# A change to a kernel

A Trainium2 kernel in raw Bass. Each change is traced through the code before it is run; then its result is given, and at the end why.

## The inputs

The reference program's inputs, by name, type and shape:

~~~text
x: float32 [4, 512, 512]
cond_2048: float32 [4, 512]
fside_BxSx1_0: float32 [4, 512, 1]
L0_cond_ada_w: float32 [512, 3072]
L0_cond_ada_b: float32 [3072]
L0_cond_qkv_w: float32 [512, 6144]
L0_cond_qkv_b: float32 [6144]
L0_cond_out_w: float32 [2048, 512]
L0_cond_out_b: float32 [512]
L0_cond_ffn_w1: float32 [512, 2048]
L0_cond_ffn_b1: float32 [2048]
L0_cond_ffn_w2: float32 [2048, 512]
L0_cond_ffn_b2: float32 [512]
L1_cond_b: float32 [512]
L2_cond_coupling: float32 [512, 512]
L2_cond_bias: float32 [512]
~~~

## The kernel

This version passes the check below. Parts that the changes do not touch are left out, as marked.

~~~python
import concourse.bass as bass
from concourse import mybir
from contextlib import ExitStack
F32 = mybir.dt.float32
I32 = mybir.dt.int32
BF16 = mybir.dt.bfloat16
F32R = mybir.dt.float32r
ACT = mybir.ActivationFunctionType
ALU = mybir.AluOpType
AX = mybir.AxisListType
P = 128
B, T, D = 4, 512, 512
TC, DC = T // P, D // P
NTILE = B * TC
HEADS, DH = 16, 128
INNER = HEADS * DH
MLP = 2048
MC = MLP // P
QSCALE = DH ** -0.5
LN_EPS = 1e-6
# ... lines 21 to 27 stand in the diff
        self.nc, self.ends = nc, {}
        def sb(name, shape, dt=F32):
            tensor = ctx.enter_context(nc.sbuf_tensor(name, shape, dt))
            self.ends[name] = nc.sbuf_base
            return tensor
        self.tok = sb("tok", [P, NTILE, D])
        self.acc = sb("acc", [P, NTILE, D])
        self.feat = sb("feat", [P, DC, B, T])
        self.gate = sb("gate", [P, 2, B, D])
        self.work = sb("work", [P, 22400])
        self.ident = sb("ident", [P, P])
        self.sel = sb("sel", [B, B, P])
        self.condT = sb("condT", [P, DC, B])
        self.adaT = sb("adaT", [P, 4, DC, B])
        self.out_b = sb("out_b", [P, D])
        self.b2 = sb("b2", [P, D])
        self.vecT = sb("vecT", [P, VECS])
        self.b1T = self.vecT[:, 0:MC]
        self.emb_s = self.vecT[:, MC:MC + NTILE]
        self.convbT = self.vecT[:, 32:32 + DC]
        self.cbiasT = self.vecT[:, 36:36 + DC]
        self.qkv_bT = self.vecT[:, 40:40 + 3 * HEADS].rearrange("p (t h) -> p t h", t=3)
        self.stats = sb("stats", [P, NTILE, 6])
        self.mv = sb("mv", [P, NTILE, 2])
        self.rstd = sb("rstd", [P, 2, NTILE])
        self.small = sb("small", [P, 64])
        self.psum = [ctx.enter_context(nc.psum_tensor(f"bank{i}", [P, 512], F32)) for i in range(8)]
        self.const_ready = ctx.enter_context(nc.semaphore("const_ready"))
        self.vec_loaded = ctx.enter_context(nc.semaphore("vec_loaded"))
        self.vecT_ready = ctx.enter_context(nc.semaphore("vecT_ready"))
        self.x_reloaded = [ctx.enter_context(nc.semaphore(f"x_reloaded{b}")) for b in range(B)]
        self.w1_loaded = ctx.enter_context(nc.semaphore("w1_loaded"))
        self.coupling_loaded = ctx.enter_context(nc.semaphore("coupling_loaded"))
    def rounded(self, name, within, start, shape):
        n = 1
        for k in within.shape[1:]:
            n *= k
        first = self.ends[within.name] - 4 * (n - start)
        return self.nc.alloc_sbuf_tensor_at(name, [P] + shape, F32R, offset=first)
    def cut(self, start, shape):
        n = 1
        for s in shape:
            n *= s
        flat = self.work[:, start:start + n]
        if len(shape) == 1:
            return flat
        names = "abc"[:len(shape)]
        return flat.rearrange(f"p ({' '.join(names)}) -> p {' '.join(names)}",
                              **{k: v for k, v in zip(names, shape)})
def layernorm_engines(nc, ctx, mem, block_name, src, shift, norm, cond_ready):
    def sem(name):
        return ctx.enter_context(nc.semaphore(f"{block_name}_{name}"))
    stat, var_ready, std_ready, norm_ready, turned, act_out, dve_out = (
        sem(n) for n in ("stat", "var_ready", "std_ready", "norm_ready", "turned", "act_out", "dve_out"))
    bank = mem.psum[4:8]
    def dve(e, src_ready):
        for b in range(B):
# ... lines 85 to 92 left out
            e.tensor_scalar(mem.rstd[:, 0, b * TC:(b + 1) * TC], mem.mv[:, b * TC:(b + 1) * TC, 1],
                            LN_EPS, None, ALU.add).then_inc(var_ready, 1)
# ... lines 95 to 100 left out
            for n, t in enumerate(tiles):
                e.tensor_scalar(norm[:, b % 2, n], src[:, t], mem.mv[:, t, 0:1],
                                mem.rstd[:, 1, t:t + 1], ALU.subtract, ALU.mult).then_inc(norm_ready, 1)
            cond_ready(e)
            for c in (1, 3):
                e.wait_ge(turned, DC * b + c + 1)
                e.tensor_scalar(mem.feat[:, c, b], bank[c][:, :], mem.adaT[:, shift + 1, c, b:b + 1],
                                mem.adaT[:, shift, c, b:b + 1], ALU.mult, ALU.add).then_inc(dve_out, 1)
    def act(e):
        for b in range(B):
# ... lines 111 to 114 left out
            for c in (0, 2):
                e.wait_ge(turned, DC * b + c + 1)
                e.activation(mem.feat[:, c, b], bank[c][:, :], ACT.Identity,
                             bias=mem.adaT[:, shift, c, b:b + 1],
                             scale=mem.adaT[:, shift + 1, c, b:b + 1]).then_inc(act_out, 1)
    def pe(e):
        for b in range(B):
            e.wait_ge(norm_ready, TC * (b + 1))
            for c in range(DC):
                if b >= 1:
                    e.wait_ge(act_out if c % 2 == 0 else dve_out, 2 * (b - 1) + c // 2 + 1)
                for n in range(TC):
                    last = e.transpose(bank[c][:, n * P:(n + 1) * P], norm[:, b % 2, n, c * P:(c + 1) * P],
                                       mem.ident[:, :])
                last.then_inc(turned, 1)
    return dve, act, pe, turned, act_out, dve_out
def prepare(nc, mem, a):
# ... lines 132 to 135 left out
    ada_b, cond = rows[:, 0:6 * D], rows[:, 6 * D:7 * D]
    vec_rows = mem.cut(19456, [P])[0:VECS]
    with ExitStack() as ctx:
        def sem(name):
            return ctx.enter_context(nc.semaphore(name))
        x_loaded = [sem(f"x_loaded{b}") for b in range(B)]
        w_loaded = [sem(f"ada_w_loaded{n}") for n in range(6)]
        cond_loaded, adab_loaded, zeroed = sem("cond_loaded"), sem("adab_loaded"), sem("zeroed")
        rows_loaded, rows_turned = sem("rows_loaded"), sem("rows_turned")
        cond_turned, condT_ready = sem("cond_turned"), sem("condT_ready")
        ada_done, ada_ready, ada_turned, adaT_ready = (sem(n) for n in ("ada_done", "ada_ready", "ada_turned", "adaT_ready"))
        gate_done, gate_ready = sem("gate_done"), sem("gate_ready")
        turned_bank, bank = mem.psum[2], mem.psum
# ... lines 149 to 154 left out
        def _(e):
            e.dma_start(cond, a["cond"]).then_inc(cond_loaded, 16)
            e.dma_start(ada_b, a["ada_b"].rearrange("(o n) -> o n", o=1).broadcast_to((B, 6 * D))).then_inc(adab_loaded, 16)
            at = 0
            for name in ("ffn_b1", "fside", "conv_b", "bias", "qkv_b"):
# ... lines 160 to 170 left out
        def _(e):
# ... lines 172 to 174 left out
            e.affine_select(out=mem.ident[:, :], in_=mem.ident[:, :], compare_op=ALU.not_equal, fill=1.0,
                            base=0, pattern=[[-1, P]], channel_multiplier=1).then_inc(mem.const_ready, 1)
            e.affine_select(out=mem.sel[:, :, :], in_=mem.sel[:, :, :], compare_op=ALU.not_equal, fill=1.0,
                            base=0, pattern=[[-1, B], [0, P]], channel_multiplier=1).then_inc(mem.const_ready, 1)
        @block.scalar
        def _(e):
# ... lines 181 to 184 left out
            for k in range(2):
                for b in range(B):
                    e.wait_ge(gate_done, k * B + b + 1)
                    e.activation(mem.gate[:, k, b], bank[b % 2][:, :], ACT.Copy).then_inc(gate_ready, 1)
        @block.tensor
        def _(e):
            e.wait_ge(mem.const_ready, 2)
            e.wait_ge(cond_loaded, 16)
            for c in range(DC):
                last = e.transpose(turned_bank[:, c * B:(c + 1) * B], cond[:, c * P:(c + 1) * P], mem.ident[0:B, 0:B])
            last.then_inc(cond_turned, 1)
            e.wait_ge(rows_loaded, 80)
            e.transpose(bank[3][:, 256:256 + VECS], vec_rows, mem.ident[0:VECS, 0:VECS]).then_inc(rows_turned, 1)
            e.wait_ge(condT_ready, 1)
            for n in range(6):
# ... lines 200 to 202 left out
                for c in range(DC):
                    last = e.matmul(bank[n % 2][0:B, :], mem.condT[:, c], ada_w[:, c, n * D:(n + 1) * D],
                                    start=(c == 0), stop=(c == DC - 1))
                last.then_inc(ada_done, 1)
            e.wait_ge(ada_ready, 6)
            for i, part in enumerate(PARTS):
                for c in range(DC):
                    at = part * D + c * P
                    last = e.transpose(bank[3][:, (i * DC + c) * B:(i * DC + c + 1) * B], ada[:, at:at + P],
                                       mem.ident[0:B, 0:B])
            last.then_inc(ada_turned, 1)
            ln_pe(e)
            for k, part in enumerate((2, 5)):
                for b in range(B):
                    if k * B + b >= 2:
                        e.wait_ge(gate_ready, k * B + b - 1)
                    e.matmul(bank[b % 2][:, :], mem.sel[:, b, :], ada[:, part * D:(part + 1) * D],
                             start=True, stop=True).then_inc(gate_done, 1)
        @block.vector
        def _(e):
# ... lines 223 to 225 left out
            e.tensor_copy(mem.vecT[:, :], bank[3][:, 256:256 + VECS]).then_inc(mem.vecT_ready, 1)
            e.wait_ge(adab_loaded, 16)
            for n in range(6):
                e.wait_ge(ada_done, n + 1)
                e.tensor_tensor(ada[:, n * D:(n + 1) * D], bank[n % 2][0:B, :], ada_b[:, n * D:(n + 1) * D],
                                ALU.add).then_inc(ada_ready, 1)
            e.wait_ge(ada_turned, 1)
            for i in range(4):
                part = bank[3][:, i * DC * B:(i + 1) * DC * B]
                e.tensor_scalar(mem.adaT[:, i].rearrange("p c b -> p (c b)"), part, float(i % 2), None,
                                ALU.add).then_inc(adaT_ready, 1)
            ln_dve(e, lambda e, b: e.wait_ge(x_loaded[b], 16))
def attention(nc, mem, a):
# ... lines 239 to 252 left out
    q, k = parts("q", T), parts("k", T)
    v_raw = place(T)
    v = parts("v", TC * DH)
    probs = place(TC, T)
    probsT = parts("probsT", TC, T)
    oT = parts("oT", T)
# ... lines 259 to 268 left out
    feat_hi = mem.rounded("feat_hi", mem.tok, 0, [DC, B, T])
    feat_lo = mem.rounded("feat_lo", mem.feat, 0, [DC, B, T])
# ... lines 271 to 275 left out
    with ExitStack() as ctx:
        def sem(name):
            return ctx.enter_context(nc.semaphore(name))
        w_loaded = [sem(f"head_loaded{i}") for i in range(2)]
        scale_set, w_scaled, w_rounded = sem("scale_set"), sem("w_scaled"), sem("w_rounded")
        w_split = [sem(f"head_split{i}") for i in range(2)]
        feat_rounded, x_reloaded = sem("feat_rounded"), mem.x_reloaded
        feat_split = [sem(f"feat_split{b}") for b in range(B)]
        acc_done, bias_scaled, bias_ready = sem("acc_done"), sem("bias_scaled"), sem("bias_ready")
        qkv_done, qk_hi, qkv_ready = sem("qkv_done"), sem("qk_hi"), sem("qkv_ready")
        score_done, max_ready, exp_ready, inv_ready = (
            sem(n) for n in ("score_done", "max_ready", "exp_ready", "inv_ready"))
        v_turned, v_hi, v_ready, p_turned, pT_hi, pT_ready = (
            sem(n) for n in ("v_turned", "v_hi", "v_ready", "p_turned", "pT_hi", "pT_ready"))
        o_done, oT_hi, oT_ready, proj_done = sem("o_done"), sem("oT_hi"), sem("oT_ready"), sem("proj_done")
        bank_qkv, bank_s, bank_o = mem.psum[0:2], mem.psum[2:4], mem.psum[6:8]
        turned_bank = [mem.psum[5], mem.psum[4]] + bank_s
# ... lines 293 to 319 left out
        def _(e):
            def split(i, count, g):
                e.wait_ge(w_loaded[i], 64 * (g + 1))
                wq = w_raw[i].rearrange("p (k t d) -> p k t d", k=DC, t=3)[:, :, 0]
                e.tensor_tensor(wq, wq, scale, ALU.mult).then_inc(w_scaled, 1)
                e.wait_ge(w_scaled, count + 1)
                e.tensor_tensor(w_hi[i][:, :], w_raw[i], ones, ALU.mult).then_inc(w_rounded, 1)
                e.tensor_tensor(ow_hi[i][:, :], ow_raw[i], ones[:, 0:D], ALU.mult).then_inc(w_rounded, 1)
                e.wait_ge(w_rounded, 2 * count + 2)
                e.tensor_tensor(w_lo[i][:, :], w_raw[i], w_hi[i][:, :], ALU.subtract).then_inc(w_split[i], 1)
                e.tensor_tensor(ow_lo[i][:, :], ow_raw[i], ow_hi[i][:, :], ALU.subtract).then_inc(w_split[i], 1)
# ... lines 331 to 334 left out
            for b in (2, 3):
                e.wait_ge(feat_rounded, b + 1)
                e.tensor_tensor(feat_lo[:, :, b], mem.feat[:, :, b], feat_hi[:, :, b], ALU.subtract).then_inc(feat_split[b], 1)
# ... lines 338 to 345 left out
        def pe_qkv(e, g, u, first):
# ... lines 347 to 349 left out
            if first and u < B:
                e.wait_ge(feat_split[b], 1)
            for t in range(3):
                m = n + t
                if not (first and m < 2):
                    e.wait_ge(qkv_ready, 3 * UNITS * g + m - 1)
                for c in range(DC):
                    last = pe_three(e, bank_qkv[m % 2][:, :], (chunk(w_hi[i], c, t), chunk(w_lo[i], c, t)),
                                    (feat_hi[:, c, b], feat_lo[:, c, b]), c == 0, c == DC - 1)
                last.then_inc(qkv_done, 1)
        def pe_project(e, g, u, t, first):
            i, U, m = (u // B) % 2, UNITS * g + u, 5 * u + 1 + t
            if t == 0:
                e.wait_ge(oT_ready, U + 1)
                if not first:
                    e.wait_ge(acc_done, TC * U)
            elif t >= 2:
                e.wait_ge(acc_done, TC * U + t - 1)
            tile = slice(t * P, (t + 1) * P)
            pe_three(e, bank_o[m % 2][:, :], (oT[0][:, tile], oT[1][:, tile]), (ow_hi[i][:, :], ow_lo[i][:, :]),
                     True, True).then_inc(proj_done, 1)
        def pe_pair(e, g, first=False, final=False):
            for u in range(UNITS):
                start = first and u == 0
                U = UNITS * g + u
                if start:
                    pe_qkv(e, g, 0, first)
                e.wait_ge(qkv_ready, 3 * U + 2)
                for t in range(TC):
                    if not (start and t < 2):
                        e.wait_ge(exp_ready, TC * U + t - 1)
                    tile = slice(t * P, (t + 1) * P)
                    pe_three(e, bank_s[t % 2][:, :], (q[0][:, tile], q[1][:, tile]), (k[0][:, :], k[1][:, :]), True, True).then_inc(score_done, 1)
                    if t == 1:
# ... lines 384 to 386 left out
                        for s in range(TC):
                            last = e.transpose(turned_bank[1][:, s * P:(s + 1) * P], v_raw[:, s * P:(s + 1) * P], mem.ident[:, :])
                        last.then_inc(v_turned, 1)
                    if t % 2 == 1 and not start:
                        for n in (t - 1, t):
                            pe_project(e, g, u - 1, n, first and u == 1)
                if not (final and u == UNITS - 1):
                    pe_qkv(e, g, u + 1, first)
                e.wait_ge(exp_ready, TC * U + TC)
                for s in range(TC):
                    if s == 1:
                        e.wait_ge(v_ready, U + 1)
                    for t in range(TC):
                        last = e.transpose(turned_bank[s][:, t * P:(t + 1) * P], probs[:, t, s * P:(s + 1) * P],
                                           mem.ident[:, :])
                    last.then_inc(p_turned, 1)
                if not start:
                    e.wait_ge(acc_done, TC * U - 1)
                for s in range(TC):
                    e.wait_ge(pT_ready, TC * U + s + 1)
                    keys = slice(s * DH, (s + 1) * DH)
                    last = pe_three(e, bank_o[(5 * u) % 2][:, :], (v[0][:, keys], v[1][:, keys]),
                                    (probsT[0][:, s], probsT[1][:, s]), s == 0, s == TC - 1)
                last.then_inc(o_done, 1)
# ... lines 411 to 414 left out
        def _(e):
            pe_pair(e, 0, first=True)
# ... lines 417 to 419 left out
        def act_qkv(e, g, u):
# ... lines 421 to 423 left out
            for t in range(2):
                e.wait_ge(qkv_done, 3 * U + t + 1)
                e.activation((q, k)[t][0][:, :], bank_qkv[(3 * u + t) % 2][:, :], ACT.Identity,
                             bias=pair_bias[:, t, i:i + 1]).then_inc(qk_hi, 1)
            e.wait_ge(qkv_done, 3 * U + 3)
            e.wait_ge(qkv_ready, 3 * U + 2)
            e.activation(v_raw, bank_qkv[(3 * u + 2) % 2][:, :], ACT.Identity,
                         bias=pair_bias[:, 2, i:i + 1]).then_inc(qkv_ready, 1)
        def act_pair(e, g, first=False, final=False):
            for u in range(UNITS):
                U = UNITS * g + u
                start = first and u == 0
                if start:
                    act_qkv(e, g, 0)
                for t in range(TC):
                    e.wait_ge(max_ready, TC * U + t + 1)
                    if t == 0 and not start:
                        e.wait_ge(p_turned, TC * U)
                        if not (first and u == 1):
                            e.wait_ge(inv_ready, U - 1)
                    e.activation(probs[:, t], bank_s[t % 2][:, :], ACT.Exp, bias=nmax[:, t:t + 1],
# ... lines 445 to 459 left out
        def _(e):
# ... lines 461 to 463 left out
            act_pair(e, 0, first=True)
# ... lines 465 to 467 left out
        def dve_rest(e, out, bank, hi):
            return e.tensor_tensor(out, bank[:, :], hi, ALU.subtract)
        def dve_qk(e, g, u):
            i, U = (u // B) % 2, UNITS * g + u
            for t in range(2):
                e.wait_ge(qk_hi, 2 * U + t + 1)
                hi, lo = (q, k)[t]
                e.scalar_tensor_tensor(out=lo[:, :], in0=bank_qkv[(3 * u + t) % 2][:, :], scalar=pair_bias[:, t, i:i + 1],
                                       in1=hi[:, :], op0=ALU.add, op1=ALU.subtract).then_inc(qkv_ready, 1)
                if t == 0:
                    e.wait_ge(qkv_ready, 3 * U + 1)
        def dve_bias(e, i, head):
            e.tensor_scalar(pair_bias[:, :, i:i + 1], mem.qkv_bT[:, :, bass.ds(head, 1)], 0.0, None, ALU.add).then_inc(bias_ready, 1)
        def dve_project(e, g, u, tiles, first):
            b, U = u % B, UNITS * g + u
            for t in tiles:
                e.wait_ge(proj_done, TC * U + t + 1)
                tile = mem.acc[:, b * TC + t]
                e.scalar_tensor_tensor(out=tile, in0=bank_o[(5 * u + 1 + t) % 2][:, :], scalar=rinv[:, t:t + 1],
                                       in1=mem.out_b[:, :] if first and u < B else tile,
                                       op0=ALU.mult, op1=ALU.add).then_inc(acc_done, 1)
        def dve_pair(e, g, first=False, final=False):
            for u in range(UNITS):
                U = UNITS * g + u
                start = first and u == 0
                if start:
                    dve_qk(e, g, 0)
                for t in range(TC):
# ... lines 496 to 499 left out
                    if t % 2 == 1 and not start:
                        dve_project(e, g, u - 1, (t - 1, t), first)
# ... lines 502 to 506 left out
                if u == 0:
                    if not first:
                        e.wait_ge(qkv_ready, 3 * U)
                        dve_bias(e, 1, 2 * g + 1)
                elif u == B and not final:
# ... lines 512 to 514 left out
                dve_rest(e, v[1][:, :], turned_bank[1], v[0][:, :]).then_inc(v_ready, 1)
# ... lines 516 to 522 left out
            if final:
                dve_project(e, g, UNITS - 1, range(TC), first)
        @block.vector
        def _(e):
            for b in (0, 1):
                e.wait_ge(feat_rounded, b + 1)
                e.tensor_tensor(feat_lo[:, :, b], mem.feat[:, :, b], feat_hi[:, :, b], ALU.subtract).then_inc(feat_split[b], 1)
            e.tensor_scalar(mem.qkv_bT[:, 0], mem.qkv_bT[:, 0], QSCALE, None, ALU.mult).then_inc(bias_scaled, 1)
# ... lines 531 to 535 left out
            dve_pair(e, 0, first=True)
# ... lines 537 to 539 left out
def feed_forward(nc, mem, a):
    w1 = mem.cut(13952, [DC, MLP])
    w2 = mem.cut(0, [MC, D])
    hT = [mem.cut(8192 + i * T, [T]) for i in range(2)]
    norm = mem.work[:, 9216:9216 + 2 * TC * D].rearrange("p (r t d) -> p r t d", r=2, t=TC)
    ffn = [mem.cut(9216 + i * D, [D]) for i in range(TC)]
    with ExitStack() as ctx:
        def sem(name):
            return ctx.enter_context(nc.semaphore(name))
        w2_loaded, gated, resid = sem("w2_loaded"), sem("gated"), sem("resid")
        h_done, hT_ready, y_done, y_out, gated_ffn, x_added = (
            sem(n) for n in ("h_done", "hT_ready", "y_done", "y_out", "gated_ffn", "x_added"))
        ffn_added = sem("ffn_added")
        ln_dve, ln_act, ln_pe, turned, act_out, dve_out = layernorm_engines(nc, ctx, mem, "ln2", mem.acc, 2, norm, lambda e: None)
        bank_h, bank_y = mem.psum[0:2], mem.psum[4:8]
# ... lines 555 to 559 left out
        def _(e):
            for t in range(NTILE):
                e.wait_ge(resid, t + 1)
                e.tensor_tensor(mem.tok[:, t], mem.tok[:, t], mem.acc[:, t], ALU.add).then_inc(x_added, 1)
        @block.tensor
        def _(e):
# ... lines 566 to 570 left out
            def batch(b):
                def hidden(m):
                    if m >= 2:
                        e.wait_ge(hT_ready, MC * b + m - 1)
                    for c in range(DC):
                        last = e.matmul(bank_h[m % 2][:, :], w1[:, c, m * P:(m + 1) * P],
                                        mem.feat[:, c, bass.ds(b, 1)].rearrange("p o t -> p (o t)"),
                                        start=(c == 0), stop=(c == DC - 1))
                    last.then_inc(h_done, 1)
                hidden(0)
                for m in range(MC):
# ... lines 582 to 584 left out
                    for t in range(TC):
                        if m == 0 and t == 0 and not isinstance(b, int):
                            e.wait_ge(y_out, TC * b)
                        last = e.matmul(bank_y[t][:, :], hT[m % 2][:, t * P:(t + 1) * P], w2[:, m],
                                        start=(m == 0), stop=(m == MC - 1))
                    last.then_inc(y_done, 1)
# ... lines 591 to 594 left out
        def _(e):
            ln_act(e)
            e.preload_act_table(ACT.Gelu)
            with e.Fori(0, B) as b:
                for m in range(MC):
# ... lines 600 to 602 left out
                    e.activation(hT[m % 2], bank_h[m % 2][:, :], ACT.Gelu, bias=mem.b1T[:, m:m + 1]).then_inc(hT_ready, 1)
        @block.vector
        def _(e):
            def gate_residual(e, b):
                for t in range(b * TC, (b + 1) * TC):
                    e.tensor_tensor(mem.acc[:, t], mem.acc[:, t], mem.gate[:, 0, b], ALU.mult).then_inc(gated, 1)
                e.wait_ge(mem.x_reloaded[b], 16)
                for t in range(b * TC, (b + 1) * TC):
                    e.wait_ge(gated, t + 1)
                    e.tensor_tensor(mem.acc[:, t], mem.acc[:, t], mem.tok[:, t], ALU.add).then_inc(resid, 1)
# ... lines 613 to 616 left out
            def batch(b):
# ... lines 618 to 620 left out
                for t in range(TC):
                    e.tensor_tensor(ffn[t], bank_y[t][:, :], mem.b2[:, :], ALU.add).then_inc(y_out, 1)
                gate = mem.gate[:, 1, bass.ds(b, 1)].rearrange("p o d -> p (o d)")
                for t in range(TC):
                    e.wait_ge(y_out, TC * b + t + 1)
                    e.tensor_tensor(ffn[t], ffn[t], gate, ALU.mult).then_inc(gated_ffn, 1)
                for t in range(TC):
                    e.wait_ge(gated_ffn, TC * b + t + 1)
                    tile = mem.tok[:, bass.ds(TC * b + t, 1)].rearrange("p o d -> p (o d)")
                    e.tensor_tensor(tile, tile, ffn[t], ALU.add).then_inc(ffn_added, 1)
# ... lines 631 to 633 left out
def convolution(nc, mem, a):
    coupling = mem.cut(0, [DC, D])
    couplingT = mem.cut(2048, [DC, D])
    with ExitStack() as ctx:
        def sem(name):
            return ctx.enter_context(nc.semaphore(name))
        turned, copied, tap, tap1 = sem("x_turned"), sem("x_copied"), sem("tap"), sem("tap_first")
        c_turned = sem("coupling_turned")
        bank = mem.psum[0:4]
# ... lines 643 to 645 left out
            e.dma_start(coupling, a["coupling"].rearrange("(c p) n -> p c n", p=P)).then_inc(mem.coupling_loaded, 16)
        @block.tensor
        def _(e):
            n = 0
            for b in range(B):
                for c in range(DC):
                    if n >= 4:
                        e.wait_ge(tap, n - 3)
                    for t in range(TC):
                        last = e.transpose(bank[n % 4][:, t * P:(t + 1) * P], mem.tok[:, b * TC + t, c * P:(c + 1) * P],
                                           mem.ident[:, :])
                    last.then_inc(turned, 1)
                    n += 1
            e.wait_ge(mem.coupling_loaded, 16)
            for c in range(DC):
                for r in range(DC):
                    last = e.transpose(mem.psum[4 + c][:, r * P:(r + 1) * P], coupling[:, r, c * P:(c + 1) * P],
                                       mem.ident[:, :])
                last.then_inc(c_turned, 1)
        @block.scalar
        def _(e):
            for n in range(B * DC):
                b, c = n // DC, n % DC
                e.wait_ge(turned, n + 1)
                e.activation(mem.feat[:, c, b], bank[n % 4][:, :], ACT.Identity,
                             bias=mem.convbT[:, c:c + 1]).then_inc(copied, 1)
            for c in range(DC):
                e.wait_ge(c_turned, c + 1)
                e.activation(couplingT[:, c], mem.psum[4 + c][:, :], ACT.Copy).then_inc(copied, 1)
        @block.vector
        def _(e):
            for n in range(B * DC):
                b, c = n // DC, n % DC
                x = bank[n % 4]
                e.wait_ge(copied, n + 1)
                for back in range(B):
                    if back:
                        e.wait_ge(tap1, n * (B - 1) + back)
                    out = mem.feat[:, c, b, back:]
                    e.scalar_tensor_tensor(out=out, in0=x[:, 0:T - back], scalar=mem.condT[:, c, B - 1 - back:B - back],
                                           in1=out, op0=ALU.mult, op1=ALU.add).then_inc(tap if back == B - 1 else tap1, 1)
def coupled_scan(nc, mem, a):
    N = DC * B
    QT = P // 4
    couplingT = mem.cut(2048, [DC, D])
    at = [4096]
    def state(n=N):
        at[0] += n
        return mem.cut(at[0] - n, [n])
    q, q2, q3, q4, q_new = (state() for _ in range(5))
    p, p2, p3, p4, p_new = (state() for _ in range(5))
    v = [state() for _ in range(4)]
    dq = [state() for _ in range(3)]
# ... lines 699 to 706 stand in the diff
    Q, PP = [q, q2, q3, q4], [p, p2, p3, p4]
# ... lines 708 to 757 stand in the diff
                    if i == 3:
                        e.wait_ge(v_ready, 4 * t + 4)
# ... lines 760 to 780 stand in the diff
                return x[:, :, bass.ds(t, 1)].rearrange("p n o -> p (n o)")
            def step(t, first=False, last=False):
                before = 0 if first else OPS * t - 1
                done = {}
                count = [0]
                def signal(name, instruction):
                    count[0] += 1
                    done[name] = count[0]
# ... lines 789 to 855 stand in the diff
    def place(*shape):
        n = 1
        for k in shape:
            n *= k
        at[0] += n
        return mem.cut(at[0] - n, list(shape))
    ones, before = place(P), place(P)
    eq, rank, one_row = place(NTILE, D), place(2, D), place(D)
    nmax, rsum, rinv = place(NTILE), place(NTILE), place(NTILE)
    count, bit_value, left = (place(B) for _ in range(3))
    candidate, found, bit, taken, next_bit = (place(B).bitcast(I32) for _ in range(5))
    ones16 = place(P).bitcast(BF16)[:, 0:P]
    unused = [place(D) for _ in range(B)]
    mask = [mem.cut(2 * P + b * TC * D // 2, [TC * D // 2]).bitcast(BF16) for b in range(B)]
    row_count, row_before, offset = place(NTILE), place(NTILE), place(NTILE)
    emb_t = mem.gate[:, 0]
    with ExitStack() as ctx:
        def sem(name):
            return ctx.enter_context(nc.semaphore(name))
        emb_loaded, const, turned, copied, max_ready, exp_ready, inv_ready, soft, prod, adj_ready = (
            sem(n) for n in ("emb_loaded", "topk_const", "x4_turned", "x4_copied", "row_max", "row_exp", "row_inv",
                             "row_soft", "adj_product", "adj_ready"))
        mask_ready, summed, counted, chosen = sem("mask_ready"), sem("summed"), sem("counted"), sem("chosen")
        tie, tie_sum, ranked, picked, masked, stored = (
            sem(n) for n in ("tie", "tie_sum", "ranked", "picked", "masked", "stored"))
        bank = mem.psum[0:4]
        block = ctx.enter_context(nc.Block())
        BITS = 31
        STEPS = BITS + 2
        @block.sync
        def _(e):
            for b in range(B):
                e.dma_start(emb_t[:, b], a["cond"][b:b + 1].broadcast_to((P, D))).then_inc(emb_loaded, 16)
            y = a["out"].rearrange("b (t p) d -> b p t d", p=P)
            for b in range(B):
                e.wait_ge(masked, TC * (b + 1))
                e.dma_start(y[b], mem.tok[:, b * TC:(b + 1) * TC]).then_inc(stored, 16)
            e.wait_ge(stored, 16 * B)
        @block.gpsimd
        def _(e):
            e.memset(ones, 1.0).then_inc(const, 1)
            e.memset(ones16, 1.0).then_inc(const, 1)
            e.memset(before, 1.0).then_inc(const, 1)
            e.wait_ge(const, 3)
            e.affine_select(out=before, in_=before, compare_op=ALU.is_gt, fill=0.0, base=0,
                            pattern=[[1, P]], channel_multiplier=-1).then_inc(const, 1)
            for n in range(NTILE):
                t = n % TC
                e.wait_ge(prod, n + 1)
                diag = mem.acc[:, n, t * P:(t + 1) * P]
                e.affine_select(out=diag, in_=diag, compare_op=ALU.not_equal, fill=-3.0e38, base=0,
                                pattern=[[-1, P]], channel_multiplier=1).then_inc(adj_ready, 1)
            for n in range(NTILE):
                e.wait_ge(picked, n + 1)
                e.tensor_tensor(mem.tok[:, n], mem.tok[:, n], eq[:, n], ALU.add).then_inc(masked, 1)
        @block.tensor
        def _(e):
            for n in range(NTILE):
# ... lines 914 to 916 left out
                for c in range(DC):
                    last = e.transpose(bank[n % 4][:, c * P:(c + 1) * P], mem.feat[:, c, b, t * P:(t + 1) * P],
                                       mem.ident[:, :])
                last.then_inc(turned, 1)
            e.wait_ge(const, 4)
            def sum_masks(step, first=False):
                for b in range(B):
                    if not first:
                        e.wait_ge(counted, B * (step - 1) + b + 1)
                    e.wait_ge(mask_ready, B * step + b + 1)
                    for t in range(TC):
                        last = e.matmul(mem.psum[b][:, :], ones16, mask[b][:, t * D:(t + 1) * D],
                                        start=(t == 0), stop=(t == TC - 1))
                    last.then_inc(summed, 1)
            sum_masks(0, first=True)
            with e.Fori(1, STEPS) as step:
                sum_masks(step)
            e.wait_ge(tie, TC - 1)
            e.matmul(mem.psum[5][:, 0:NTILE], before, row_count, start=True, stop=False)
            e.matmul(mem.psum[5][:, 0:NTILE], ones, row_before, start=False, stop=True).then_inc(tie_sum, 1)
        @block.scalar
        def _(e):
            e.preload_act_table(ACT.Exp)
            for n in range(NTILE + 1):
                if n < NTILE:
                    e.wait_ge(turned, n + 1)
                    e.activation(mem.tok[:, n], bank[n % 4][:, :], ACT.Copy).then_inc(copied, 1)
                if n >= 1:
                    e.wait_ge(max_ready, n)
                    e.activation(mem.acc[:, n - 1], mem.tok[:, n - 1], ACT.Exp, bias=nmax[:, n - 1:n],
                                 accum_out=rsum[:, n - 1:n]).then_inc(exp_ready, 1)
            with e.Fori(0, STEPS) as step:
                for b in range(B):
                    e.wait_ge(summed, B * step + b + 1)
                    e.activation(unused[b], mem.psum[b][:, :], ACT.Copy, accum_out=count[:, b:b + 1]).then_inc(counted, 1)
        @block.vector
        def _(e):
            e.wait_ge(emb_loaded, 16 * B)
            def weigh(n):
# ... lines 956 to 959 left out
                e.tensor_scalar(mem.acc[:, n], mem.acc[:, n], rinv[:, n:n + 1], T ** -0.5, ALU.mult, ALU.mult).then_inc(soft, 1)
                e.wait_ge(soft, n + 1)
                e.scalar_tensor_tensor(out=mem.acc[:, n], in0=emb_t[:, b], scalar=mem.emb_s[:, n:n + 1],
                                       in1=mem.acc[:, n], op0=ALU.mult, op1=ALU.mult).then_inc(prod, 1)
# ... lines 964 to 987 left out
            chain(e.tensor_scalar(found, count, float(TOPK), -1.0, ALU.is_lt, ALU.mult))
# ... lines 989 to 993 left out
            with e.Fori(1, BITS) as k:
                done = [0]
                def link(instruction):
                    instruction.then_inc(chosen, 1)
                    done[0] += 1
                def need(n):
                    e.wait_ge(chosen, CHAIN * k + (head - CHAIN) + n)
                link(e.tensor_scalar(bit, bit, 1, None, ALU.logical_shift_right))
                need(1)
                for g in range(2):
                    pair = slice(2 * g, 2 * g + 2)
                    link(e.tensor_tensor(next_bit[:, pair], found[:, pair], bit[:, pair], ALU.bitwise_xor))
                for g in range(2):
                    pair = slice(2 * g, 2 * g + 2)
                    e.wait_ge(counted, B * k + 2 * g + 2)
                    link(e.scalar_tensor_tensor(out=taken[:, pair], in0=count[:, pair], scalar=float(TOPK),
                                                in1=bit_value[:, pair], op0=ALU.is_ge, op1=ALU.mult))
                    need(done[0])
                    link(e.tensor_tensor(candidate[:, pair], next_bit[:, pair], taken[:, pair], ALU.bitwise_xor))
                    link(e.tensor_tensor(found[:, pair], found[:, pair], taken[:, pair], ALU.bitwise_xor))
                    if g == 1:
                        link(e.tensor_scalar(bit_value, bit_value, 0.5, None, ALU.mult))
                        need(done[0])
                    else:
                        need(done[0] - 1)
                    compare_candidate(g)
                assert done[0] == CHAIN
            steps[0] = head + CHAIN * (BITS - 1)
            e.wait_ge(counted, B * (BITS + 1))
            chain(e.scalar_tensor_tensor(out=taken, in0=count, scalar=float(TOPK), in1=bit_value,
                                         op0=ALU.is_ge, op1=ALU.mult))
# ... lines 1025 to 1028 left out
            e.wait_ge(counted, B * STEPS)
            chain(e.tensor_scalar(left, count, -1.0, float(TOPK), ALU.mult, ALU.add))
            for n in range(NTILE):
                b = n // TC
                last = e.tensor_scalar(eq[:, n], mem.acc[:, n], threshold[:, b:b + 1], None, ALU.is_equal, ALU.add,
                                       accum_out=row_count[:, n:n + 1])
            chain(last)
            rows, sums = (r.rearrange("p (b t) -> p t b", b=B) for r in (row_count, row_before))
            chain(e.memset(sums[:, 0], 0.0))
            for t in range(1, TC):
                e.tensor_tensor(sums[:, t], sums[:, t - 1], rows[:, t - 1], ALU.add).then_inc(tie, 1)
                e.wait_ge(tie, t)
            e.wait_ge(tie_sum, 1)
            chain(e.tensor_copy(offset, mem.psum[5][:, 0:NTILE]))
            for n in range(NTILE):
                b = n // TC
                e.tensor_tensor_scan(rank[:, n % 2], one_row, eq[:, n], offset[:, n:n + 1], ALU.mult, ALU.add).then_inc(ranked, 1)
                e.wait_ge(ranked, 2 * n + 1)
                e.scalar_tensor_tensor(out=eq[:, n], in0=rank[:, n % 2], scalar=left[:, b:b + 1], in1=eq[:, n],
                                       op0=ALU.is_le, op1=ALU.mult).then_inc(ranked, 1)
                e.wait_ge(ranked, 2 * n + 2)
                e.scalar_tensor_tensor(out=eq[:, n], in0=mem.acc[:, n], scalar=threshold[:, b:b + 1], in1=eq[:, n],
                                       op0=ALU.is_gt, op1=ALU.add).then_inc(picked, 1)
INPUTS = {"x": "x", "cond": "cond_2048", "fside": "fside_BxSx1_0", "ada_w": "L0_cond_ada_w", "ada_b": "L0_cond_ada_b",
          "qkv_w": "L0_cond_qkv_w", "qkv_b": "L0_cond_qkv_b", "out_w": "L0_cond_out_w", "out_b": "L0_cond_out_b",
          "ffn_w1": "L0_cond_ffn_w1", "ffn_b1": "L0_cond_ffn_b1", "ffn_w2": "L0_cond_ffn_w2", "ffn_b2": "L0_cond_ffn_b2",
          "conv_b": "L1_cond_b", "coupling": "L2_cond_coupling", "bias": "L2_cond_bias"}
def program(nc, a):
    with ExitStack() as ctx:
        mem = Memory(nc, ctx)
# ... lines 1059 to 1064 left out
def kernel(**inputs):
# ... lines 1066 to 1074 left out
    a["out"] = nc.dram_tensor("out", (B, T, D), F32, kind="ExternalOutput").ap()
# ... lines 1076 to 1078 left out
~~~

## The check

Each version is built for the chip and then run in the instruction-level simulator with its race detector on. The run must end, and the outputs must be finite and agree with the reference within bounds. A version can fail by a data race, a semaphore race, a deadlock, NaN or inf, wrong values, a read of memory that it has not written, or a refusal by the build. The simulator fills memory that was never written with NaN and refuses most reads of bytes that still belong to an earlier tile.

## Change 1, to the kernel above

~~~diff
--- before.py
+++ after.py
@@ -21,7 +21,7 @@
 TOPK = 5120
 H_STEP, EPSILON, ALPHA, BETA, CLAMP = 0.01, 0.08, 0.7, 0.8, 20.0
 P_SHIFT = ALPHA / BETA
-KEEP_WARM = 8
+KEEP_WARM = 4
 VECS = MC + NTILE + 2 * DC + 3 * HEADS
 class Memory:
     def __init__(self, nc, ctx):
@@ -699,8 +699,9 @@
     square, cubic, drive, bias, dq_sum, v_mid, v_ends, v_sum, lessp0, lessp, lead_dq = (
         state() for _ in range(11))
     lead, base, partial = ([state() for _ in range(2)] for _ in range(3))
-    tanh_q = state()
-    back = [state(P) for _ in range(2)]
+    tanh_q = [state() for _ in range(2)]
+    back = [state(P // 2) for _ in range(2)]
+    HALF = [slice(h * N // 2, (h + 1) * N // 2) for h in range(2)]
     idle = mem.cut(at[0], [P]).bitcast(BF16)[:, 0:P]
     x = mem.feat[:, :, :, :].rearrange("p c b t -> p (c b) t")
     C = [H_STEP / 2, H_STEP / 2, H_STEP, H_STEP / 6]
@@ -708,50 +709,57 @@
     with ExitStack() as ctx:
         def sem(name):
             return ctx.enter_context(nc.semaphore(name))
-        set_up, vec, q_ready, q_clipped, v_ready, p_ready, square_ready, lessp_ready = (
-            sem(n) for n in ("scan_set_up", "vec", "q_ready", "q_clipped", "v_ready", "p_ready", "square_ready",
-                             "lessp_ready"))
+        set_up, vec, q_ready, q_clipped, v_ready, p_ready, lessp_ready = (
+            sem(n) for n in ("scan_set_up", "vec", "q_ready", "q_clipped", "v_ready", "p_ready", "lessp_ready"))
         tanh_ready, m_ready, dq_ready, v_mid_ready, v_ends_ready = (
             sem(n) for n in ("tanh_ready", "m_ready", "dq_ready", "v_mid_ready", "v_ends_ready"))
         STEPS = 6
         assert (T - 2) % STEPS == 0
+        bank = [mem.psum[0:2], mem.psum[2:4]]
         block = ctx.enter_context(nc.Block())
         @block.scalar
         def _(e):
             e.preload_act_table(ACT.Tanh)
             with e.Fori(0, T) as t:
                 for i in range(4):
-                    e.wait_ge(q_ready, 4 * t + i + 1)
-                    e.activation(tanh_q, Q[i] if i else q_new, ACT.Tanh).then_inc(tanh_ready, 1)
+                    for h in range(2):
+                        e.wait_ge(q_ready, 8 * t + 2 * i + h + 1)
+                        e.activation(tanh_q[i % 2][:, HALF[h]], (Q[i] if i else q_new)[:, HALF[h]],
+                                     ACT.Tanh).then_inc(tanh_ready, 1)
         @block.tensor
         def _(e):
-            e.wait_ge(set_up, 4 + B)
+            e.wait_ge(set_up, 6 + B)
+            def share(i, half, chunks):
+                for c in chunks:
+                    for j in range(4):
+                        cols = couplingT[:, c].rearrange("p (s j k) -> p j s k", s=DC, j=4)[:, j, 2 * half:2 * half + 2]
+                        last = e.matmul(bank[i % 2][half][QT * j:QT * j + B, 0:P // 2],
+                                        tanh_q[i % 2][:, B * c:B * c + B], cols,
+                                        start=(c == 0), stop=(c == DC - 1), tile_position=(0, QT * j))
+                return last
             with e.Fori(0, T) as t:
                 for i in range(4):
-                    e.wait_ge(tanh_ready, 4 * t + i + 1)
-                    for c in range(DC):
-                        for j in range(4):
-                            cols = couplingT[:, c].rearrange("p (s j k) -> p j s k", s=DC, j=4)[:, j]
-                            last = e.matmul(mem.psum[i % 2][QT * j:QT * j + B, 0:P], tanh_q[:, B * c:B * c + B], cols,
-                                            start=(c == 0), stop=(c == DC - 1), tile_position=(0, QT * j))
-                    last.then_inc(m_ready, 1)
+                    e.wait_ge(tanh_ready, 8 * t + 2 * i + 1)
+                    share(i, 0, (0, 1))
+                    share(i, 1, (0,))
+                    e.wait_ge(tanh_ready, 8 * t + 2 * i + 2)
+                    share(i, 0, (2, 3)).then_inc(m_ready, 1)
+                    share(i, 1, (1, 2, 3)).then_inc(m_ready, 1)
                     for _ in range(KEEP_WARM):
-                        e.matmul(mem.psum[2][:, 0:P], idle, idle, start=True, stop=True)
+                        e.matmul(mem.psum[4][:, 0:P], idle, idle, start=True, stop=True)
         @block.gpsimd
         def _(e):
-            e.wait_ge(set_up, 5 + B)
+            e.wait_ge(set_up, 7 + B)
             with e.Fori(0, T) as t:
                 for i in range(4):
-                    if i == 0:
-                        e.wait_ge(q_clipped, t + 1)
-                    else:
-                        e.wait_ge(q_ready, 4 * t + i + 1)
-                    e.tensor_tensor(square, Q[i], Q[i], ALU.mult).then_inc(square_ready, 1)
+                    if i > 0:
+                        e.wait_ge(q_ready, 8 * t + 2 * i + 2)
+                        if i == 1:
+                            e.wait_ge(q_clipped, t + 1)
+                        e.tensor_tensor(dq[i - 1], Q[i], q, ALU.subtract).then_inc(dq_ready, 1)
                     if i < 3:
                         e.wait_ge(p_ready, 3 * t + i + 1)
                         e.tensor_tensor(lessp, drive, PP[i + 1], ALU.subtract).then_inc(lessp_ready, 1)
-                    if i > 0:
-                        e.tensor_tensor(dq[i - 1], Q[i], q, ALU.subtract).then_inc(dq_ready, 1)
                     if i == 2:
                         e.wait_ge(v_ready, 4 * t + 3)
                         e.tensor_tensor(v_mid, v[1], v[2], ALU.add).then_inc(v_mid_ready, 1)
@@ -760,21 +768,21 @@
                         e.tensor_tensor(v_ends, v[0], v[3], ALU.add).then_inc(v_ends_ready, 1)
         @block.vector
         def _(e):
-            e.memset(mem.psum[0][:, 0:P], 0.0).then_inc(set_up, 1)
-            e.memset(mem.psum[1][:, 0:P], 0.0).then_inc(set_up, 1)
+            for n in range(4):
+                e.memset(mem.psum[n][:, 0:P // 2], 0.0).then_inc(set_up, 1)
             e.memset(idle, 0.0).then_inc(set_up, 1)
             cond = mem.condT[:, :, :].rearrange("p c b -> p (c b)")
             e.tensor_scalar(p, cond, -P_SHIFT, None, ALU.add).then_inc(set_up, 1)
             for b in range(B):
                 e.tensor_scalar(bias.rearrange("p (c b) -> p c b", b=B)[:, :, b], mem.cbiasT, -P_SHIFT, None,
                                 ALU.add).then_inc(set_up, 1)
-            e.wait_ge(set_up, 4 + B)
-            e.tensor_copy(q_new, cond).then_inc(q_ready, 1)
+            e.wait_ge(set_up, 6 + B)
+            e.tensor_copy(q_new, cond).then_inc(q_ready, 2)
             e.tensor_tensor(drive, x[:, :, 0], bias, ALU.add).then_inc(set_up, 1)
             e.tensor_copy(q, cond).then_inc(q_clipped, 1)
-            e.wait_ge(set_up, 5 + B)
+            e.wait_ge(set_up, 7 + B)
             e.wait_ge(q_clipped, 1)
-            OPS = 29
+            OPS = 37
             def fma(out, in0, scalar, in1, op1=ALU.add):
                 return e.scalar_tensor_tensor(out=out, in0=in0, scalar=scalar, in1=in1, op0=ALU.mult, op1=op1)
             def x_at(t):
@@ -789,67 +797,90 @@
                     instruction.then_inc(vec, 1)
                 def need(*names):
                     e.wait_ge(vec, before + max(done[n] for n in names))
+                def half(i, h, beside):
+                    e.wait_ge(m_ready, 8 * t + 2 * i + h + 1)
+                    signal("back", e.transpose(back[h], bank[i % 2][h][:, 0:P // 2]))
+                    back_at = done["back"]
+                    beside()
+                    done["back"] = back_at
+                    need("back", "base")
+                    coupled = back[h].rearrange("p (c r) -> p c r", c=DC // 2)[:, :, 0:B]
+                    to = Q[i + 1] if i < 3 else q_new
+                    fma(to[:, HALF[h]].rearrange("p (c b) -> p c b", b=B), coupled, C[i],
+                        base[i % 2][:, HALF[h]].rearrange("p (c b) -> p c b", b=B)).then_inc(q_ready, 1)
+                def nothing():
+                    pass
                 for i in range(4):
                     qi, pi, c, even = Q[i], PP[i], C[i], i % 2
-                    fma(v[i], pi, -BETA, qi).then_inc(v_ready, 1)
+                    def p_stage():
+                        e.wait_ge(v_ready, 4 * t + i + 1)
+                        fma(PP[i + 1], v[i], c * EPSILON, p).then_inc(p_ready, 1)
+                    def next_lead():
+                        e.wait_ge(lessp_ready, 3 * t + i + 1)
+                        signal(f"lead{i + 1}", fma(lead[1 - even], lessp, C[i + 1], q))
                     if i == 0:
                         signal("lessp0", e.tensor_tensor(lessp0, drive, p, ALU.subtract))
-                    if i < 3:
-                        e.wait_ge(v_ready, 4 * t + i + 1)
-                        fma(PP[i + 1], v[i], c * EPSILON, p).then_inc(p_ready, 1)
+                        if not first:
+                            e.wait_ge(q_ready, 8 * t + 2)
+                            e.tensor_scalar(q, q_new, CLAMP, -CLAMP, ALU.min, ALU.max).then_inc(q_clipped, 1)
+                        e.wait_ge(q_clipped, t + 1)
+                    signal("square", e.tensor_tensor(square, qi, qi, ALU.mult))
                     if i == 0:
-                        need("lessp0")
                         signal("lead0", fma(lead[0], lessp0, c, q))
-                    e.wait_ge(square_ready, 4 * t + i + 1)
+                    elif i < 3:
+                        signal("partial", fma(partial[even], qi, c, lead[even]))
+                    else:
+                        signal("partial3", fma(partial[0], qi, c, lead_dq))
+                    fma(v[i], pi, -BETA, qi).then_inc(v_ready, 1)
+                    need("square")
                     signal("cubic", fma(cubic, square, -1 / 3, qi, ALU.mult))
-                    if i < 3:
-                        need(f"lead{i}")
+                    if i == 0:
+                        need("lead0")
                         signal("partial", fma(partial[even], qi, c, lead[even]))
-                    if i == 1 and not first:
-                        signal("trace", e.tensor_tensor(x_at(t - 1), x_at(t - 1), q, ALU.add))
+                    elif i < 3:
+                        p_stage()
+                    elif not last:
+                        signal("drive", e.tensor_tensor(drive, x_at(t + 1), bias, ALU.add))
                     if i < 3:
                         need("partial", "cubic")
                         signal("base", fma(base[even], cubic, c, partial[even]))
-                        e.wait_ge(lessp_ready, 3 * t + i + 1)
-                        signal(f"lead{i + 1}", fma(lead[1 - even], lessp, C[i + 1], q))
-                    if i == 2:
-                        e.wait_ge(dq_ready, 3 * t + 2)
-                        signal("dq_sum", fma(dq_sum, dq[1], 2.0, dq[0]))
-                        need("dq_sum", "lead3")
-                        signal("lead_dq", fma(lead_dq, dq_sum, 1 / 3, lead[1]))
-                    if i == 3:
-                        need("lead_dq")
-                        signal("partial3", fma(partial[0], qi, c, lead_dq))
-                        if not last:
-                            signal("drive", e.tensor_tensor(drive, x_at(t + 1), bias, ALU.add))
-                        need("partial3", "cubic")
-                        signal("partial", fma(partial[1], cubic, c, partial[0]))
-                        e.wait_ge(v_mid_ready, t + 1)
-                        e.wait_ge(v_ends_ready, t + 1)
-                        signal("v_sum", fma(v_sum, v_mid, 2.0, v_ends))
+                        half(i, 0, p_stage if i == 0 else next_lead)
+                        if i == 1 and not first:
+                            signal("trace", e.tensor_tensor(x_at(t - 1), x_at(t - 1), q, ALU.add))
+                        if i == 2:
+                            e.wait_ge(dq_ready, 3 * t + 2)
+                            signal("dq_sum", fma(dq_sum, dq[1], 2.0, dq[0]))
+                        def lead_with_dq():
+                            need("dq_sum", "lead3")
+                            signal("lead_dq", fma(lead_dq, dq_sum, 1 / 3, lead[1]))
+                        half(i, 1, (next_lead, nothing, lead_with_dq)[i])
+                    else:
+                        e.wait_ge(dq_ready, 3 * t + 3)
+                        signal("partial", fma(partial[1], dq[2], 1 / 3, partial[0]))
                         need("partial")
-                        e.wait_ge(dq_ready, 3 * t + 3)
-                        signal("base", fma(base[1], dq[2], 1 / 3, partial[1]))
+                        signal("base", fma(base[1], cubic, c, partial[1]))
+                        def sum_v():
+                            e.wait_ge(v_mid_ready, t + 1)
+                            e.wait_ge(v_ends_ready, t + 1)
+                            signal("v_sum", fma(v_sum, v_mid, 2.0, v_ends))
+                        half(3, 0, sum_v)
                         need("v_sum")
                         signal("p_new", fma(p_new, v_sum, C[3] * EPSILON, p))
-                        need("p_new")
-                        signal("p", e.tensor_scalar(p, p_new, CLAMP - P_SHIFT, -CLAMP - P_SHIFT, ALU.min, ALU.max))
-                    e.wait_ge(m_ready, 4 * t + i + 1)
-                    signal("back", e.transpose(back[even], mem.psum[even][:, 0:P]))
-                    need("back", "base")
-                    coupled = back[even].rearrange("p (c r) -> p c r", c=DC)[:, :, 0:B]
-                    to = Q[i + 1] if i < 3 else q_new
-                    fma(to.rearrange("p (c b) -> p c b", c=DC), coupled, c,
-                        base[even].rearrange("p (c b) -> p c b", c=DC)).then_inc(q_ready, 1)
-                    e.wait_ge(q_ready, 4 * t + i + 2)
-                e.tensor_scalar(q, q_new, CLAMP, -CLAMP, ALU.min, ALU.max).then_inc(q_clipped, 1)
-                e.wait_ge(q_clipped, t + 2)
+                        def clip_p():
+                            need("p_new")
+                            signal("p", e.tensor_scalar(p, p_new, CLAMP - P_SHIFT, -CLAMP - P_SHIFT, ALU.min, ALU.max))
+                        half(3, 1, clip_p)
+                    if i < 3:
+                        e.wait_ge(q_ready, 8 * t + 2 * i + 4)
                 assert last or count[0] == OPS - first, count
             step(0, first=True)
             with e.Fori(0, (T - 2) // STEPS) as k:
                 for n in range(STEPS):
                     step(k * STEPS + (1 + n))
             step(T - 1, last=True)
+            e.wait_ge(q_ready, 8 * T + 2)
+            e.tensor_scalar(q, q_new, CLAMP, -CLAMP, ALU.min, ALU.max).then_inc(q_clipped, 1)
+            e.wait_ge(q_clipped, T + 1)
             e.tensor_tensor(x_at(T - 1), x_at(T - 1), q, ALU.add).then_inc(vec, 1)
 def top_k(nc, mem, a):
     at = [0]
~~~

### Trace

1. Hunks in order.
   - `KEEP_WARM` goes from 8 to 4.
   - `tanh_q` becomes two [P,16] buffers, `back` two [P,64] buffers, and `HALF` is slices 0:8 and 8:16.
   - `square_ready` goes and `bank` becomes psum[0:2] and psum[2:4].
   - The scalar block does eight half-tanh ops per step.
   - The tensor block gets `share`, `m_ready` rises 8 per step, and the warming matmuls move to psum[4].
   - Gpsimd loses the square and computes `dq` first.
   - Vector setup has four PSUM memsets, `q_ready` starts at 2, and `OPS` is 37.
   - The step body is rebuilt around `half`, with clips of `q` and `p` moved.

2. Is `OPS = 37` right? For a middle step the signals are as follows.
   - i=0: lessp0 1, square 2, lead0 3, cubic 4, partial 5, base 6, back 7, back 8, lead1 9.
   - i=1: square 10, partial 11, cubic 12, base 13, back 14, lead2 15, trace 16, back 17.
   - i=2: square 18, partial 19, cubic 20, base 21, back 22, lead3 23, dq_sum 24, back 25, lead_dq 26.
   - i=3: square 27, partial3 28, cubic 29, drive 30, partial 31, base 32, back 33, v_sum 34, p_new 35, back 36, p 37.

   Step 0 lacks trace and gives 36, so `before = OPS * t - 1` is exact.

3. Setup counts: four memsets, idle, `p` and B bias ops make 6+B, and `drive` makes 7+B. The tensor engine waits 6+B, gpsimd 7+B. The increments agree.

4. `q_ready`: 2 at setup, then one per `half`, eight per step. Scalar waits at t=0 are 1, 2 for q_new, 3, 4 for Q[1], up to 7, 8 for Q[3]. At t=1 they start at 9, which `half(3,0)` supplies. Vector's `8 * t + 2 * i + 4` at i=0 is 4, after both halves. After T steps the total is 8T+2, as the tail waits. `q_clipped` is 1, then t+1 in step t, then T+1. No deadlock shows here.

5. Geometry. `cols` is [P,2,32], 64 columns, matching `0:P // 2`. The 32x32 transpose puts bank row 32j+b, column 32s+k at partition 32j+k, column 32s+b. `coupled` takes two chunks by four batches, and `HALF[h]` is chunks 2h and 2h+1. The mapping is right. `share` covers chunks 0,1 then 2,3 for half 0, and 0 then 1,2,3 for half 1; chunk 1 of tanh comes from the first half anyway.

6. PSUM groups. Can the interleaved halves clear each other's bits? Half 0 and half 1 sit in different banks, and the four `j` groups in one bank sit in different quadrants. The Trainium skill's page "PSUM — Partial Sum Buffer" states that a starting matmul clears bits per bank and quadrant, so the sums survive. Rows 4 to 31 of each quadrant come from the memsets, which cover the 64 columns read.

7. Bank sharing in time. Vector transposes `bank[i % 2][0]` while the tensor engine writes `bank[i % 2][1]`: separate banks. Stage i+2 reuses a bank only after tanh of stage i+2, which needs `q_ready` from `half(i+1,0)`, issued after vector itself waited for both transposes of stage i. psum[4] has no other user in this block.

8. `tanh_q` reuse. Stage i overwrites the buffer of stage i-2 after `half(i-1,0)`, which waited on `m_ready` from stage i-1. Matmuls complete in program order, so stage i-2 has been read. This is safe.

9. Gpsimd. `lessp` is rewritten at stage i only after `p_ready` from a `p_stage` that follows `next_lead` of stage i-1. `dq` is read by vector after `dq_ready` 3t+2 or 3t+3. The clip that overwrites `q` in step t+1 follows the 3t+3 wait, so gpsimd has finished reading `q`. `v_ends_ready` is waited for before the next step rewrites `v`.

10. Vector's own read-after-write, stages 0 to 2. Square is covered by `need("square")`; lead0 by `need("lead0")`; base by `need("back", "base")`. lead1 and lead2 are covered by the closing `q_ready` wait, whose increment comes from a later instruction of the same engine. lead_dq is covered the same way before stage 3.

11. Stage 3: is `partial3` awaited before its reader? The writer is `signal("partial3", fma(partial[0], qi, c, lead_dq))`, number 28. The v fma follows, then `need("square")`, which waits for only 27. Cubic is 29 and drive 30. Then `e.wait_ge(dq_ready, 3 * t + 3)` and `fma(partial[1], dq[2], 1 / 3, partial[0])` reads `partial[0]`. That dq increment depends on `q_ready` 8t+8, on clipping and on gpsimd alone, all met without `partial3`. The removed lines held `need("partial3", "cubic")`; the new text has no such wait before the read. `need("partial")` comes after it. Vector's queue is FIFO, but does that suffice? The Trainium skill's page "VectorE: DVE Perf Modes" says the drain does not make a same-engine read-after-write safe, and that the back end treats one as needing a semaphore. The same page reports that one intervening op removed the measured staleness, and here two or three intervene, so on silicon the value probably survives. For a detector that orders accesses by semaphores, nothing orders these two. The suspicion stands.

12. Is `p` awaited across the step edge? `clip_p` signals `p` as 37 after the transpose at 36. Then `done["back"] = back_at` restores 36, so `need("back", "base")` waits only for 36. The q_new fma follows, with no closing wait since `if i < 3` is false. The next step opens with `e.tensor_tensor(lessp0, drive, p, ALU.subtract)`; the wait on `q_ready` 8t+2 comes only after it. With t=0: vec at 36 means p's predecessor; p brings... step 0 lacks trace, so back is 35 and p is 36, and the wait is for 35. Step 1's `lessp0` reads `p` with nothing waited on for that write. This is a second unordered read, met in every step from t=1. The old text put `p` before a transpose that was then awaited, which covered it.

13. Remaining places. `x_at(T - 1)` in the tail is ordered by `q_clipped` T+1. The trace at i=1 reads a clipped `q`. The space change is minus 112 words. Arithmetic: partial[1] plus cubic equals the old base, reordered, so values stay near the reference when executed in order.

14. Weighing. Counts, layouts and banks hold. Two same-engine reads lack any wait: `partial[0]` in step 0, stage 3, met first, and `p` at step 1's opening. The surrounding code waits on such dependences even with instructions between, as `need("lead0")` does across the v fma and cubic. The forecast is a data race reported on the vector engine; the chance of a pass rests on the detector accepting queue order with instructions in between.

Verdict before the run: it fails with a data race (chance of passing: 17 in 100).

### Result

The version failed with a data race.

~~~text
RaceCondition: Single-core race (core 0)
READ(work) without proper synchronization with prior op WRITE(work) which is DVE instruction #1405, but this READ is only synchronized with DVE instructions through #1404.
Prior Instruction I-7120 : DVE TensorTensor wait:S[q_clipped]>=1 out=[dt.float32@work_set+4496:[[22400, 128], [1, 16]]] in=[dt.float32@work_set+4400:[[22400, 128], [1, 16]], dt.float32@work_set+4176:[[22400, 128], [1, 16]]] op=AluOpType.subtract  update:S[vec]++1
Current Instruction I-7123 : DVE TensorScalarPtr out=[dt.float32@work_set+4544:[[22400, 128], [1, 16]]] in=[dt.float32@work_set+4496:[[22400, 128], [1, 16]], 0.005, dt.float32@work_set+4096:[[22400, 128], [1, 16]]] op0=AluOpType.mult reverse0=False op1=AluOpType.add reverse1=False apply_transpose=False is_tensor_scalar_addr=False is_scalar_tensor_tensor=True is_tensor_tensor_scan=False negate_second_output=False  update:S[vec]++1
~~~

## Trying a fix

The prior instruction I-7120 writes work_set+4496, which is `lessp0`, from `drive` (+4400) and `p` (+4176). The current I-7123 reads +4496 with 0.005 and `q` (+4096): it is `signal("lead0", fma(lead[0], lessp0, c, q))`. In step 0 only `e.wait_ge(q_clipped, t + 1)` and the square lie between them. That count comes from the setup copy, so the wait reaches DVE #1404, not write #1405. The change dropped `need("lessp0")`. A wait on that `vec` count directly before the reader restores the order. Steps 11 and 12 name two like slips: `partial[0]` wants `need("partial3")`, and `p` wants a wait at the step edge. The existing wait on `q_ready` 8t+2 counts an instruction behind the clip of `p`, so `lessp0` can be issued after it.

~~~diff
--- before.py
+++ after.py
@@ -820,11 +820,12 @@
                         signal(f"lead{i + 1}", fma(lead[1 - even], lessp, C[i + 1], q))
                     if i == 0:
-                        signal("lessp0", e.tensor_tensor(lessp0, drive, p, ALU.subtract))
                         if not first:
                             e.wait_ge(q_ready, 8 * t + 2)
                             e.tensor_scalar(q, q_new, CLAMP, -CLAMP, ALU.min, ALU.max).then_inc(q_clipped, 1)
+                        signal("lessp0", e.tensor_tensor(lessp0, drive, p, ALU.subtract))
                         e.wait_ge(q_clipped, t + 1)
                     signal("square", e.tensor_tensor(square, qi, qi, ALU.mult))
                     if i == 0:
+                        need("lessp0")
                         signal("lead0", fma(lead[0], lessp0, c, q))
                     elif i < 3:
@@ -857,4 +858,5 @@
                     else:
                         e.wait_ge(dq_ready, 3 * t + 3)
+                        need("partial3")
                         signal("partial", fma(partial[1], dq[2], 1 / 3, partial[0]))
                         need("partial")
~~~

Each of the three reads now follows a wait that counts its write or a later vector instruction. The added waits name signals already issued, so they cannot deadlock. `lessp0` stays the first `vec` signal and no signal is added, so `OPS` remains 37 and no space changes. A recount of the other vector, Pool, scalar and matmul dependences found none open. What remains is a fault hidden behind this early stop, or values drifting past the bounds through the reordered sum. Chance of passing: 86 in 100.

The patched version passed the check.

The run confirms that the patched version passes; it was not run on a chip. The patch cures the fault and leaves `OPS` at 37. No run tested the three edits apart. It gives up one overlap: `lessp0` now waits for the last half of `q_new` and follows the clip of `q`. From t=1 the `q_clipped` wait therefore no longer covers `lessp0`, and `need("lessp0")` does so at every step.

## Why change 1 failed

The deciding rule, stated on the Trainium skill's page "VectorE: DVE Perf Modes", is that the drain does not make a same-engine read-after-write safe, and that the compiler's back end treats one as needing a semaphore. The race detector asked for such an order here. Before the change, `need("lessp0")` stood directly before the read. That page also reports that one intervening DVE op removed the measured staleness. Here `square` intervenes, so harm on a chip is likely absent but not settled (not run).

The trace in hindsight. The forecast was right, but by the wrong pair: the trace reached the kind of fault, a dropped `need` between two vector ops, and missed the pair reported. Step 10 checked "lead0 by `need("lead0")`" and never asked who awaits `lessp0`. Step 14 is false in "Two same-engine reads lack any wait" and "met first": `lessp0` into lead0 makes three, and comes earlier in step 0. Steps 11 and 12 hold in the code, but the failing run stopped before either, and no run showed them alone. The patched version closes both.

To carry over. When a rewrite reorders a chain of vector instructions and drops `need` calls, list each operand's writer and the wait that covers it, first trip included, since a wait on a counter already met by setup orders nothing later.
